# A change to a kernel

A Trainium2 kernel in Tile for eight cores. Each change is traced through the code before it is run; then its result is given, and at the end why.

## The inputs

From the reference program:

~~~python
kernel_name = 'mk_macaron_d1_jaxref_r4_090946'
~~~

The reference program's inputs, by name, type and shape, before any split over the cores:

~~~text
L0_attn_x: bfloat16 [16, 512, 256]
L0_attn_Wq: bfloat16 [256, 256]
L0_attn_bq: bfloat16 [256]
L0_attn_Wk: bfloat16 [256, 256]
L0_attn_bk: bfloat16 [256]
L0_attn_Wv: bfloat16 [256, 256]
L0_attn_bv: bfloat16 [256]
L0_attn_Wf: bfloat16 [256, 256]
L0_attn_bf: bfloat16 [256]
L0_ffn_router_w: bfloat16 [256, 16]
L0_ffn_wg_r: bfloat16 [16, 256, 64]
L0_ffn_wu_r: bfloat16 [16, 256, 64]
L0_ffn_wd_r: bfloat16 [16, 64, 256]
L0_ffn_wg_s: bfloat16 [2, 256, 128]
L0_ffn_wu_s: bfloat16 [2, 256, 128]
L0_ffn_wd_s: bfloat16 [2, 128, 256]
~~~

## The kernel

This version passes the check below.

~~~python
import numpy as np
import concourse.bass as bass
import concourse.tile as tile
from concourse import mybir
from concourse.libnrt import ArmIdentity
from concourse.kernels.custom_comms.operand import get_peer_info
F32 = mybir.dt.float32
I32 = mybir.dt.int32
F16 = mybir.dt.float16
BF16 = mybir.dt.bfloat16
ALU = mybir.AluOpType
ACTF = mybir.ActivationFunctionType
AX = mybir.AxisListType
ENG = mybir.EngineType
NB = 2
NT = 4
D = 256
NE = 16
H = 16
HD = 16
EPS = 1e-5
def input_shard_spec():
    return {"L0_attn_x": (("core_a", "core_b", "hbm"), None, None)}
def _tables():
    base = 24.0 ** (1.0 / 8)
    slopes = (1.0 / base ** np.arange(1, 9, dtype=np.float32)).astype(np.float32)
    c = np.zeros((128, 2, 4, 512), np.float32)
    pos = np.arange(512, dtype=np.float32)
    tile_of = pos // 128
    upper = (pos % 128) >= 64
    for g in range(4):
        for h4 in range(4):
            h = g * 4 + h4
            fwd = h < 8
            s = 4.0 * float(slopes[h % 8]) * (1.0 if fwd else -1.0)
            hi = float(np.float16(s))
            lo = float(np.float16(s - hi))
            r = 32 * h4 + 16
            c[r, 0, g] = hi
            c[r + 1, 0, g] = lo
            c[r + 2, 0, g] = pos
            c[r + 3, 0, g] = pos
            c[r, 1, g] = pos
            c[r + 1, 1, g] = pos
            c[r + 2, 1, g] = -hi
            c[r + 3, 1, g] = -lo
            for kt in range(4):
                here = tile_of == kt
                qm = here & (~upper if fwd else upper)
                km = here & (upper if fwd else ~upper)
                c[r + 4 + kt, 0, g] = np.where(qm, -1600.0, 0.0)
                c[r + 4 + kt, 1, g] = np.where(km, 1.0, 0.0)
    return c.reshape(128, 4096).astype(np.float16)
def kernel(tc, ins, outs):
    nc = tc.nc
    x_in = ins["L0_attn_x"]
    out = outs[0]
    V, S, G, T = nc.vector, nc.scalar, nc.gpsimd, nc.tensor
    from contextlib import ExitStack
    with ExitStack() as es:
        ep = es.enter_context
        cp = ep(tc.sbuf_pool(name="const", bufs=1))
        wk = ep(tc.sbuf_pool(name="work", bufs=2))
        big = ep(tc.psum_pool(name="big", bufs=3))
        msc = ep(tc.psum_pool(name="msc", bufs=2))
        dr = ep(tc.tile_pool(name="dram", bufs=2, space=bass.MemoryType.DRAM))
        x_bf = cp.tile([128, NB, NT, D], BF16, name="x_bf")
        nc.sync.dma_start(out=x_bf[:, 0], in_=x_in[0].rearrange("(t p) d -> p t d", p=128))
        nc.sync.dma_start(out=x_bf[:, 1], in_=x_in[1].rearrange("(t p) d -> p t d", p=128))
        warm = cp.tile([128, 1], F32, name="warm")
        V.memset(warm[:], 0.0)
        S.activation(warm[:], warm[:], ACTF.Silu)
        const = nc.inline_tensor(_tables(), name="attn_tables")
        idc = nc.inline_tensor(np.eye(128, dtype=np.float16), name="ident_tab")
        identh = cp.tile([128, 128], F16, name="identh")
        nc.scalar.dma_start(out=identh[:], in_=idc[:])
        wr = cp.tile([128, 2, NE], BF16, name="wr")
        nc.scalar.dma_start(out=wr[:], in_=ins["L0_ffn_router_w"].rearrange("(k p) e -> p k e", p=128))
        idc32 = nc.inline_tensor(np.eye(128, dtype=np.float32), name="ident32_tab")
        identf = cp.tile([128, 128], F32, name="identf")
        nc.scalar.dma_start(out=identf[:], in_=idc32[:])
        identb = cp.tile([128, 128], BF16, name="identb")
        V.tensor_copy(identb[:], identh[:])
        wgs = cp.tile([128, 2, 2, 128], BF16, name="wgs")
        wus = cp.tile([128, 2, 2, 128], BF16, name="wus")
        for n in range(2):
            nc.sync.dma_start(out=wgs[:, :, n], in_=ins["L0_ffn_wg_s"][n].rearrange("(k p) m -> p k m", p=128))
            nc.sync.dma_start(out=wus[:, :, n], in_=ins["L0_ffn_wu_s"][n].rearrange("(k p) m -> p k m", p=128))
        wg = cp.tile([128, 2, NE, 64], BF16, name="wg")
        wu = cp.tile([128, 2, NE, 64], BF16, name="wu")
        for q in range(2):
            e0, e1 = 8 * q, 8 * q + 8
            for k in range(2):
                nc.sync.dma_start(out=wg[:, k, e0:e1], in_=ins["L0_ffn_wg_r"][e0:e1, k * 128:(k + 1) * 128].rearrange("e p m -> p e m"))
                nc.sync.dma_start(out=wu[:, k, e0:e1], in_=ins["L0_ffn_wu_r"][e0:e1, k * 128:(k + 1) * 128].rearrange("e p m -> p e m"))
        wds = cp.tile([128, 2, D], BF16, name="wds")
        nc.sync.dma_start(out=wds[:], in_=ins["L0_ffn_wd_s"].rearrange("n m d -> m n d"))
        wd = cp.tile([128, 8, D], BF16, name="wd")
        nc.sync.dma_start(out=wd[:], in_=ins["L0_ffn_wd_r"].rearrange("(j w) m d -> (w m) j d", w=2))
        bqk = cp.tile([128, 2, 4], BF16, name="bqk")
        avgm = cp.tile([128, 128], BF16, name="avgm")
        V.memset(avgm[:], 1.0 / D)
        pw = msc.tile([128, NE], F32, name="pw", tag="m")
        for k in range(2):
            T.matmul(pw[:], avgm[:], wr[:, k], start=(k == 0), stop=(k == 1))
        wrc = cp.tile([128, 2, NE], F32, name="wrc")
        for k in range(2):
            V.tensor_tensor(wrc[:, k], wr[:, k], pw[:], op=ALU.subtract)
        xr = [cp.tile([128, NT, D], F32, name=f"xr{b}") for b in range(NB)]
        vv = [cp.tile([128, NT, H, HD + 1], F16, name=f"vv{b}") for b in range(NB)]
        yb = [cp.tile([128, NT, D], BF16, name=f"yb{b}") for b in range(NB)]
        recv = [dr.tile([7, 128, NT, D], BF16, name=f"recv{b}", bufs=1) for b in range(NB)]
        def stats(src, s):
            st = wk.tile([128, NT, 6], F32, name="st" + s, bufs=1)
            mv = wk.tile([128, NT, 2], F32, name="mv" + s, bufs=1)
            ve = wk.tile([128, NT], F32, name="ve" + s, bufs=1)
            rs = wk.tile([128, NT], F32, name="rs" + s, bufs=1)
            for t in range(NT):
                V.bn_stats(st[:, t], src[:, t])
                V.bn_aggr(mv[:, t], st[:, t])
            V.tensor_scalar_add(ve[:], mv[:, :, 1], EPS)
            nt = wk.tile([128, NT], F32, name="nt" + s, bufs=1)
            V.tensor_scalar(rs[:].bitcast(I32), ve[:].bitcast(I32), -0.5, float(0x5F3759DF), op0=ALU.mult, op1=ALU.add)
            for _ in range(3):
                V.scalar_tensor_tensor(nt[:], rs[:], 1.0, rs[:], op0=ALU.mult, op1=ALU.mult)
                V.tensor_tensor(nt[:], nt[:], ve[:], op=ALU.mult)
                V.tensor_scalar(nt[:], nt[:], -0.5, 1.5, op0=ALU.mult, op1=ALU.add)
                V.tensor_tensor(rs[:], rs[:], nt[:], op=ALU.mult)
            return mv, rs
        def ln(src, s, mr=None):
            mv, rs = mr or stats(src, s)
            hi = wk.tile([128, NT, D], F16, name="xh" + s, bufs=1)
            ps = msc.tile([128, NT, 2, 128], F16, name="pst", tag="m")
            for t in range(NT):
                V.tensor_scalar(hi[:, t], src[:, t], mv[:, t, 0:1], rs[:, t:t + 1], op0=ALU.subtract, op1=ALU.mult)
                for k in range(2):
                    T.transpose(ps[:, t, k], hi[:, t, k * 128:(k + 1) * 128], identh[:])
            xt = wk.tile([128, 2, NT * 128], F16, name=f"xt{s}", bufs=1)
            S.copy(xt[:].rearrange("p k (t n) -> p k t n", t=NT), ps[:].rearrange("p t k n -> p k t n"))
            return xt
        def router(src, s, rs):
            xf = wk.tile([128, NT, 2, 128], F32, name="xf", bufs=1)
            if src.dtype == F32:
                ps = big.tile([128, NT, 2, 128], F32, name="psr", tag="b")
            else:
                ps = big.tile([128, NT, 2, 128], src.dtype, name="psr2", tag="b")
            for t in range(NT):
                for k in range(2):
                    T.transpose(ps[:, t, k], src[:, t, k * 128:(k + 1) * 128], (identf if src.dtype == F32 else identb)[:])
            S.copy(xf[:].rearrange("p t k n -> p (t k n)"), ps[:].rearrange("p t k n -> p (t k n)"))
            pl = msc.tile([128, NT, NE], F32, name="pl", tag="m")
            for t in range(NT):
                for k in range(2):
                    T.matmul(pl[:, t], xf[:, t, k], wrc[:, k], start=(k == 0), stop=(k == 1))
            lg = wk.tile([128, NT, NE], F32, name="lg")
            V.tensor_tensor(lg[:], pl[:], rs[:].unsqueeze(2).to_broadcast([128, NT, NE]), op=ALU.mult)
            top = wk.tile([128, NT, 8], F32, name="top")
            for t in range(NT):
                V.max(top[:, t], lg[:, t])
            e = wk.tile([128, NT, NE], F32, name="e")
            V.tensor_tensor(e[:], lg[:], top[:, :, 0:1].to_broadcast([128, NT, NE]), op=ALU.subtract)
            if src.dtype == F32:
                S.activation(e[:], e[:], ACTF.Exp)
            else:
                S.activation(e[:], e[:], ACTF.Tanh, scale=0.5)
                em = wk.tile([128, NT, NE], F32, name="em")
                V.tensor_scalar(em[:], e[:], -1.0, 1.0, op0=ALU.mult, op1=ALU.add)
                V.reciprocal(em[:], em[:])
                V.scalar_tensor_tensor(e[:], e[:], 1.0, em[:], op0=ALU.add, op1=ALU.mult)
            mk = wk.tile([128, NT, NE], F32, name="mk")
            V.tensor_tensor(mk[:], lg[:], top[:, :, 1:2].to_broadcast([128, NT, NE]), op=ALU.is_ge)
            V.tensor_tensor(mk[:], mk[:], e[:], op=ALU.mult)
            ss = wk.tile([128, NT], F32, name="ss")
            dn = wk.tile([128, NT], F32, name="dn")
            V.reduce_sum(ss[:], e[:], axis=AX.X)
            V.reduce_sum(dn[:], mk[:], axis=AX.X)
            V.scalar_tensor_tensor(dn[:], ss[:], 1e-9, dn[:], op0=ALU.mult, op1=ALU.add)
            V.reciprocal(dn[:], dn[:])
            cm = wk.tile([128, NT, NE], F16, name="cm")
            V.tensor_tensor(cm[:], mk[:], dn[:].unsqueeze(2).to_broadcast([128, NT, NE]), op=ALU.mult)
            pc = msc.tile([16, NT * 128], F16, name="pc", tag="m")
            for t in range(NT):
                T.transpose(pc[:, t * 128:(t + 1) * 128], cm[:, t], identh[:])
            ct = wk.tile([16, NT * 128], F16, name="ct")
            V.tensor_copy(ct[:], pc[:])
            cd = dr.tile([NE, NT * 128], F16, name="cd")
            nc.sync.dma_start(out=cd[:], in_=ct[:])
            cb = wk.tile([128, 8, NT * 128], F16, name="cb")
            cv = cd[:].rearrange("(j w) n -> w j n", w=2)
            for w in range(2):
                last = nc.sync.dma_start(out=cb[64 * w:64 * w + 64], in_=cv[w].partition_broadcast(64))
            return cb, last
        def ffn_pre(b, src):
            mr = stats(src, f"{b}")
            cb = router(src, f"{b}", mr[1])
            return ln(src, f"{b}", mr), cb
        def ffn_gu(xh, cbl, silu):
            cb = cbl[0]
            hh = wk.tile([128, 10, 512], F16, name="hh")
            for j in range(10):
                pg = big.tile([128, 2, 512], F32, name="pg", tag="b")
                for u in range(2):
                    for k in range(2):
                        if j < 2:
                            w = (wgs, wus)[u][:, k, j]
                        else:
                            w = (wg, wu)[u][:, k, 2 * (j - 2):2 * (j - 2) + 2].rearrange("p e m -> p (e m)")
                        T.matmul(pg[:, u], w, xh[:, k], start=(k == 0), stop=(k == 1))
                th = wk.tile([128, 512], F32, name="th")
                if silu:
                    S.activation(th[:], pg[:, 0], ACTF.Silu)
                else:
                    S.activation(th[:], pg[:, 0], ACTF.Tanh, scale=0.5)
                    V.scalar_tensor_tensor(th[:], th[:], 1.0, pg[:, 0], op0=ALU.add, op1=ALU.mult)
                if j < 2:
                    V.tensor_tensor(hh[:, j], th[:], pg[:, 1], op=ALU.mult)
                else:
                    hp = wk.tile([128, 512], F32, name="hp", bufs=14)
                    V.tensor_tensor(hp[:], th[:], pg[:, 1], op=ALU.mult)
                    G.tensor_tensor(hh[:, j], hp[:], cb[:, j - 2], op=ALU.mult)
            return hh
        def ffn_down(hh, src, dst, silu):
            for t in range(NT):
                pd = msc.tile([128, 512], F32, name="pd", tag="m")
                for j in range(10):
                    w = wds[:, j] if j < 2 else wd[:, j - 2]
                    T.matmul(pd[:, :D], hh[:, j, t * 128:(t + 1) * 128], w, start=(j == 0), stop=(j == 9))
                V.scalar_tensor_tensor(dst[:, t], pd[:, :D], 0.5 if silu else 0.25, src[:, t], op0=ALU.mult, op1=ALU.add)
        def attn(b):
            xh = ln(xr[b], f"{b}")
            G.tensor_tensor(xr[b][:], xr[b][:], btot[:].unsqueeze(1).to_broadcast([128, NT, D]), op=ALU.add)
            qk = [wk.tile([128, 4, 512], F16, name=f"qk{i}") for i in range(2)]
            def proj(g):
                for i in range(2):
                    pq = msc.tile([128, 512], F32, name="pq", tag="m")
                    for k in range(2):
                        T.matmul(pq[:], wqk[:, i, k, g].rearrange("p h d -> p (h d)"), xh[:, k], start=(k == 0), stop=(k == 1))
                    V.scalar_tensor_tensor(qk[i][:, g], pq[:], bq32[:, i, g:g + 1], ctab[:, i, g], op0=ALU.add, op1=ALU.add)
            def vproj():
                for t in range(NT):
                    pv = msc.tile([128, 512], F32, name="pv", tag="m")
                    for k in range(2):
                        T.matmul(pv[:, :D], xh[:, k, t * 128:(t + 1) * 128], wraw[:, 2, k], start=(k == 0), stop=(k == 1))
                    S.copy(vv[b][:, t, :, 0:HD], pv[:, :D].rearrange("p (h d) -> p h d", h=H))
            ao = wk.tile([128, NT, D], F16, name="ao")
            def scores(g):
                fwd = g < 2
                pts = [None] * NT
                for i, kts in enumerate(((0,), (1, 3), (2,)) if fwd else ((3,), (2, 0), (1,))):
                    spans = []
                    o = 0
                    for kt in kts:
                        n0 = kt * 128 if fwd else 0
                        n = 512 - kt * 128 if fwd else (kt + 1) * 128
                        spans.append((kt, o, n0, n))
                        o += n
                    pt = wk.tile([128, 4, o], BF16, name=f"pt{i}", bufs=3)
                    for hp in range(2):
                        sc = big.tile([128, 2, 512], F32, name="sc", tag="b")
                        for kt, o0, n0, n in spans:
                            for h2 in range(2):
                                r = 32 * (hp * 2 + h2)
                                T.matmul(
                                    sc[:, h2, o0:o0 + n],
                                    qk[1][r:r + 32, g, kt * 128:(kt + 1) * 128],
                                    qk[0][r:r + 32, g, n0:n0 + n],
                                    start=True, stop=True,
                                )
                        S.activation(pt[:, 2 * hp:2 * hp + 2], sc[:, :, :o], ACTF.Exp, scale=0.25)
                    for kt, o0, n0, n in spans:
                        dg = o0 if fwd else o0 + n - 128
                        G.affine_select(
                            out=pt[:, :, dg:dg + 128], in_=pt[:, :, dg:dg + 128],
                            compare_op=ALU.is_ge, fill=0.0, base=0,
                            pattern=[[0, 4], [1 if fwd else -1, 128]],
                            channel_multiplier=-1 if fwd else 1,
                        )
                        pts[kt] = (pt, n0 - o0)
                return pts
            def pv_(g, pts):
                fwd = g < 2
                pa = msc.tile([128, NT, 4, HD + 1], F32, name="pa", tag="m")
                for t in range(NT):
                    kts = list(range(t + 1)) if fwd else list(range(t, NT))
                    for h4 in range(4):
                        for i, kt in enumerate(kts):
                            pt, n0 = pts[kt]
                            T.matmul(
                                pa[:, t, h4], pt[:, h4, t * 128 - n0:t * 128 - n0 + 128], vv[b][:, kt, g * 4 + h4],
                                start=(i == 0), stop=(i == len(kts) - 1),
                            )
                rz = wk.tile([128, NT, 4], F32, name="rz")
                V.reciprocal(rz[:], pa[:, :, :, HD])
                V.tensor_tensor(
                    ao[:, :, g * 64:(g + 1) * 64].rearrange("p t (h d) -> p t h d", h=4),
                    pa[:, :, :, 0:HD], rz[:].unsqueeze(3).to_broadcast([128, NT, 4, HD]), op=ALU.mult,
                )
            proj(0)
            yield
            prev = None
            for g in range(4):
                cur = scores(g)
                if g < 3:
                    proj(g + 1)
                if g == 0:
                    vproj()
                if prev is not None:
                    pv_(g - 1, prev)
                prev = cur
                yield
            pv_(3, prev)
            pt_ = msc.tile([128, 2, NT, 128], F16, name="pat", tag="m")
            for k in range(2):
                for t in range(NT):
                    T.transpose(pt_[:, k, t], ao[:, t, k * 128:(k + 1) * 128], identh[:])
            at = wk.tile([128, 2, 512], F16, name="at")
            S.copy(at[:].rearrange("p k n -> p (k n)"), pt_[:].rearrange("p k t n -> p (k t n)"))
            for t in range(NT):
                po = msc.tile([128, 512], F32, name="po", tag="m")
                for k in range(2):
                    T.matmul(po[:, :D], at[:, k, t * 128:(t + 1) * 128], wraw[:, 3, k], start=(k == 0), stop=(k == 1))
                V.tensor_tensor(xr[b][:, t], po[:, :D], xr[b][:, t], op=ALU.add)
        pre = [ffn_pre(b, x_bf[:, b]) for b in range(NB)]
        hh0 = ffn_gu(*pre[0], True)
        ffn_down(hh0, x_bf[:, 0], xr[0], True)
        G.memset(bqk[:], 0.0)
        with tc.issue_after(pre[0][1][1].ins):
            wraw = cp.tile([128, 4, 2, D], BF16, name="wraw")
            for i, n in enumerate("qkvf"):
                nc.sync.dma_start(out=wraw[:, i], in_=ins["L0_attn_W" + n].rearrange("(k p) d -> p k d", p=128))
            for i, n in enumerate("qk"):
                src = ins["L0_attn_b" + n].rearrange("(g h d) -> h d g", g=4, h=4)
                for h4 in range(4):
                    nc.sync.dma_start(out=bqk[32 * h4:32 * h4 + 16, i], in_=src[h4])
            bv = cp.tile([128, 2, 1], BF16, name="bv")
            nc.sync.dma_start(out=bv[:], in_=ins["L0_attn_bv"].rearrange("(k p o) -> p k o", p=128, o=1))
            bfr = cp.tile([1, D], BF16, name="bfr")
            nc.sync.dma_start(out=bfr[:], in_=ins["L0_attn_bf"].rearrange("(o d) -> o d", o=1))
            ctab = cp.tile([128, 2, 4, 512], F16, name="ctab")
            nc.sync.dma_start(out=ctab[:].rearrange("p i g n -> p (i g n)"), in_=const[:])
        for b in range(NB):
            G.memset(vv[b][:, :, :, HD:HD + 1], 1.0)
        onesb = cp.tile([1, 128], BF16, name="onesb")
        G.memset(onesb[:], 1.0)
        wqk = cp.tile([128, 2, 2, 4, 4, 32], BF16, name="wqk")
        G.memset(wqk[:], 0.0)
        for i in range(2):
            for k in range(2):
                G.tensor_copy(
                    wqk[:, i, k, :, :, 0:16],
                    wraw[:, i, k].rearrange("p (g h d) -> p g h d", g=4, h=4),
                )
        bq32 = cp.tile([128, 2, 4], F32, name="bq32")
        G.tensor_copy(bq32[:], bqk[:])
        btot = cp.tile([128, D], F32, name="btot")
        bvb = cp.tile([128, 2, 128], BF16, name="bvb")
        G.tensor_copy(bvb[:], bv[:].to_broadcast([128, 2, 128]))
        pb = msc.tile([128, 512], F32, name="pb", tag="m")
        for k in range(2):
            T.matmul(pb[:, :D], bvb[:, k], wraw[:, 3, k], start=(k == 0), stop=False)
        T.matmul(pb[:, :D], onesb[:], bfr[:], start=False, stop=True)
        V.tensor_copy(btot[:], pb[:, :D])
        at0, at1 = attn(0), attn(1)
        next(at0)
        hh1 = ffn_gu(*pre[1], True)
        ffn_down(hh1, x_bf[:, 1], xr[1], True)
        for a in (at0, at1, at0, at1, at0, at1, at0, at1):
            next(a)
        for _ in at0:
            pass
        pre0 = ffn_pre(0, xr[0])
        for _ in at1:
            pass
        pres = [pre0, ffn_pre(1, xr[1])]
        where = {}
        for k in range(256):
            a = ArmIdentity(k, n=256)
            where[(k // 128, a.logical)] = a
        with tc.collective(replica_groups=[list(range(8))], shared_outs=[r[:] for r in recv], sems=NB) as cc:
            hhs = []
            for b in range(NB):
                hhs.append(ffn_gu(*pres[b], b == 1))
            for b in range(NB):
                ffn_down(hhs[b], xr[b], yb[b], b == 1)
                nc.sync.dma_start(out=out[b].rearrange("(t p) d -> p t d", p=128), in_=yb[b][:])
                for arm in tc.SwitchCoreId([ENG.Pool, ENG.SP], n=256):
                    r = arm.logical % 8
                    if r:
                        dst = where[(int(arm) // 128, arm.logical - r)]
                        p = get_peer_info(arm.pa, dst.pa)
                        cc.remote_dma(
                            recv[b][r - 1], yb[b][:], remote_sem=cc.sems[b],
                            pid=p.peer_pid, routing_id=p.peer_routing_id, dma_engine_mask=p.peer_dma_mask,
                        )
                    else:
                        if b == 0:
                            cc.wait_entry_barrier(synchronizes=[recv[0][:]])
                        inc = 0
                        for q in range(1, 8):
                            src = where[(int(arm) // 128, arm.logical + q)]
                            inc += get_peer_info(src.pa, arm.pa).peer_dma_mask.bit_count()
                        cc.wait_inc(cc.sems[b], inc, acquire=[recv[b][:]])
                        for q in range(1, 8):
                            nc.sync.dma_start(
                                out=out[2 * q + b].rearrange("(t p) d -> p t d", p=128), in_=recv[b][q - 1],
                            )
~~~

## The check

Each version is built for the chip and then run in the instruction-level simulator with its race detector on. The run must end, and the outputs must be finite and agree with the reference within bounds. A version can fail by a data race, a semaphore race, a deadlock, NaN or inf, wrong values, a read of memory that it has not written, or a refusal by the build. The simulator fills memory that was never written with NaN and refuses most reads of bytes that still belong to an earlier tile. Tile gives a tile its slot at its first write; tiles of one tag take their slots in the order in which the code first writes them, while other ready work may be reordered; a deadlock over slots is found when the kernel is built.

## Change 1, to the kernel above

~~~diff
--- before.py
+++ after.py
@@ -79,8 +79,6 @@
         idc32 = nc.inline_tensor(np.eye(128, dtype=np.float32), name="ident32_tab")
         identf = cp.tile([128, 128], F32, name="identf")
         nc.scalar.dma_start(out=identf[:], in_=idc32[:])
-        identb = cp.tile([128, 128], BF16, name="identb")
-        V.tensor_copy(identb[:], identh[:])
         wgs = cp.tile([128, 2, 2, 128], BF16, name="wgs")
         wus = cp.tile([128, 2, 2, 128], BF16, name="wus")
         for n in range(2):
@@ -98,14 +96,6 @@
         wd = cp.tile([128, 8, D], BF16, name="wd")
         nc.sync.dma_start(out=wd[:], in_=ins["L0_ffn_wd_r"].rearrange("(j w) m d -> (w m) j d", w=2))
         bqk = cp.tile([128, 2, 4], BF16, name="bqk")
-        avgm = cp.tile([128, 128], BF16, name="avgm")
-        V.memset(avgm[:], 1.0 / D)
-        pw = msc.tile([128, NE], F32, name="pw", tag="m")
-        for k in range(2):
-            T.matmul(pw[:], avgm[:], wr[:, k], start=(k == 0), stop=(k == 1))
-        wrc = cp.tile([128, 2, NE], F32, name="wrc")
-        for k in range(2):
-            V.tensor_tensor(wrc[:, k], wr[:, k], pw[:], op=ALU.subtract)
         xr = [cp.tile([128, NT, D], F32, name=f"xr{b}") for b in range(NB)]
         vv = [cp.tile([128, NT, H, HD + 1], F16, name=f"vv{b}") for b in range(NB)]
         yb = [cp.tile([128, NT, D], BF16, name=f"yb{b}") for b in range(NB)]
@@ -127,10 +117,10 @@
                 V.tensor_scalar(nt[:], nt[:], -0.5, 1.5, op0=ALU.mult, op1=ALU.add)
                 V.tensor_tensor(rs[:], rs[:], nt[:], op=ALU.mult)
             return mv, rs
-        def ln(src, s, mr=None):
-            mv, rs = mr or stats(src, s)
+        def ln(src, s):
+            mv, rs = stats(src, s)
             hi = wk.tile([128, NT, D], F16, name="xh" + s, bufs=1)
-            ps = msc.tile([128, NT, 2, 128], F16, name="pst", tag="m")
+            ps = msc.tile([128, NT, 2, 128], F16, name="pst", tag="m", bufs=2)
             for t in range(NT):
                 V.tensor_scalar(hi[:, t], src[:, t], mv[:, t, 0:1], rs[:, t:t + 1], op0=ALU.subtract, op1=ALU.mult)
                 for k in range(2):
@@ -138,22 +128,30 @@
             xt = wk.tile([128, 2, NT * 128], F16, name=f"xt{s}", bufs=1)
             S.copy(xt[:].rearrange("p k (t n) -> p k t n", t=NT), ps[:].rearrange("p t k n -> p k t n"))
             return xt
-        def router(src, s, rs):
-            xf = wk.tile([128, NT, 2, 128], F32, name="xf", bufs=1)
-            if src.dtype == F32:
-                ps = big.tile([128, NT, 2, 128], F32, name="psr", tag="b")
-            else:
-                ps = big.tile([128, NT, 2, 128], src.dtype, name="psr2", tag="b")
-            for t in range(NT):
-                for k in range(2):
-                    T.transpose(ps[:, t, k], src[:, t, k * 128:(k + 1) * 128], (identf if src.dtype == F32 else identb)[:])
-            S.copy(xf[:].rearrange("p t k n -> p (t k n)"), ps[:].rearrange("p t k n -> p (t k n)"))
-            pl = msc.tile([128, NT, NE], F32, name="pl", tag="m")
-            for t in range(NT):
-                for k in range(2):
-                    T.matmul(pl[:, t], xf[:, t, k], wrc[:, k], start=(k == 0), stop=(k == 1))
+        def router(b, src):
+            mv, rs = stats(src, f"{b}")
+            xh = wk.tile([128, 2, 512], F16, name=f"xt{b}", bufs=1)
+            xl = wk.tile([128, 2, 512], F16, name="xl", bufs=1)
+            pl = msc.tile([128, NT, NE], F32, name="pl", tag="m", bufs=2)
+            for h in range(2):
+                ps = msc.tile([128, 2, 2, 128], F32, name="psr", tag="m", bufs=2)
+                for i in range(2):
+                    t = 2 * h + i
+                    xn = wk.tile([128, D], F32, name="xn", bufs=4)
+                    V.tensor_scalar(xn[:], src[:, t], mv[:, t, 0:1], rs[:, t:t + 1], op0=ALU.subtract, op1=ALU.mult)
+                    for k in range(2):
+                        T.transpose(ps[:, k, i], xn[:, k * 128:(k + 1) * 128], identf[:])
+                hv = xh[:, :, 256 * h:256 * h + 256]
+                S.copy(hv, ps[:].rearrange("p k i n -> p k (i n)"))
+                V.tensor_tensor(xl[:, :, 256 * h:256 * h + 256], ps[:].rearrange("p k i n -> p k (i n)"), hv, op=ALU.subtract)
+            for t in range(NT):
+                n = 0
+                for part in (xh, xl):
+                    for k in range(2):
+                        T.matmul(pl[:, t], part[:, k, t * 128:(t + 1) * 128], wr[:, k], start=(n == 0), stop=(n == 3))
+                        n += 1
             lg = wk.tile([128, NT, NE], F32, name="lg")
-            V.tensor_tensor(lg[:], pl[:], rs[:].unsqueeze(2).to_broadcast([128, NT, NE]), op=ALU.mult)
+            V.tensor_copy(lg[:], pl[:])
             top = wk.tile([128, NT, 8], F32, name="top")
             for t in range(NT):
                 V.max(top[:, t], lg[:, t])
@@ -178,7 +176,7 @@
             V.reciprocal(dn[:], dn[:])
             cm = wk.tile([128, NT, NE], F16, name="cm")
             V.tensor_tensor(cm[:], mk[:], dn[:].unsqueeze(2).to_broadcast([128, NT, NE]), op=ALU.mult)
-            pc = msc.tile([16, NT * 128], F16, name="pc", tag="m")
+            pc = msc.tile([16, NT * 128], F16, name="pc", tag="m", bufs=2)
             for t in range(NT):
                 T.transpose(pc[:, t * 128:(t + 1) * 128], cm[:, t], identh[:])
             ct = wk.tile([16, NT * 128], F16, name="ct")
@@ -189,39 +187,41 @@
             cv = cd[:].rearrange("(j w) n -> w j n", w=2)
             for w in range(2):
                 last = nc.sync.dma_start(out=cb[64 * w:64 * w + 64], in_=cv[w].partition_broadcast(64))
-            return cb, last
+            return xh, (cb, last)
         def ffn_pre(b, src):
-            mr = stats(src, f"{b}")
-            cb = router(src, f"{b}", mr[1])
-            return ln(src, f"{b}", mr), cb
-        def ffn_gu(xh, cbl, silu):
+            return router(b, src)
+        def ffn_gu(xh, cbl, silu, wide):
             cb = cbl[0]
             hh = wk.tile([128, 10, 512], F16, name="hh")
             for j in range(10):
-                pg = big.tile([128, 2, 512], F32, name="pg", tag="b")
+                if wide and j % 3:
+                    pr = big.tile([128, 2, 512], F32, name="pg", tag="sc", bufs=2)
+                    pg = [pr[:, 0], pr[:, 1]]
+                else:
+                    pg = [big.tile([128, 512], F32, name="pg" + n, tag="p" + n)[:] for n in "gu"]
                 for u in range(2):
                     for k in range(2):
                         if j < 2:
                             w = (wgs, wus)[u][:, k, j]
                         else:
                             w = (wg, wu)[u][:, k, 2 * (j - 2):2 * (j - 2) + 2].rearrange("p e m -> p (e m)")
-                        T.matmul(pg[:, u], w, xh[:, k], start=(k == 0), stop=(k == 1))
+                        T.matmul(pg[u], w, xh[:, k], start=(k == 0), stop=(k == 1))
                 th = wk.tile([128, 512], F32, name="th")
                 if silu:
-                    S.activation(th[:], pg[:, 0], ACTF.Silu)
+                    S.activation(th[:], pg[0], ACTF.Silu)
                 else:
-                    S.activation(th[:], pg[:, 0], ACTF.Tanh, scale=0.5)
-                    V.scalar_tensor_tensor(th[:], th[:], 1.0, pg[:, 0], op0=ALU.add, op1=ALU.mult)
+                    S.activation(th[:], pg[0], ACTF.Tanh, scale=0.5)
+                    V.scalar_tensor_tensor(th[:], th[:], 1.0, pg[0], op0=ALU.add, op1=ALU.mult)
                 if j < 2:
-                    V.tensor_tensor(hh[:, j], th[:], pg[:, 1], op=ALU.mult)
+                    V.tensor_tensor(hh[:, j], th[:], pg[1], op=ALU.mult)
                 else:
                     hp = wk.tile([128, 512], F32, name="hp", bufs=14)
-                    V.tensor_tensor(hp[:], th[:], pg[:, 1], op=ALU.mult)
+                    V.tensor_tensor(hp[:], th[:], pg[1], op=ALU.mult)
                     G.tensor_tensor(hh[:, j], hp[:], cb[:, j - 2], op=ALU.mult)
             return hh
         def ffn_down(hh, src, dst, silu):
             for t in range(NT):
-                pd = msc.tile([128, 512], F32, name="pd", tag="m")
+                pd = msc.tile([128, 512], F32, name="pd", tag="m", bufs=2)
                 for j in range(10):
                     w = wds[:, j] if j < 2 else wd[:, j - 2]
                     T.matmul(pd[:, :D], hh[:, j, t * 128:(t + 1) * 128], w, start=(j == 0), stop=(j == 9))
@@ -232,13 +232,13 @@
             qk = [wk.tile([128, 4, 512], F16, name=f"qk{i}") for i in range(2)]
             def proj(g):
                 for i in range(2):
-                    pq = msc.tile([128, 512], F32, name="pq", tag="m")
+                    pq = msc.tile([128, 512], F32, name="pq", tag="m", bufs=2)
                     for k in range(2):
                         T.matmul(pq[:], wqk[:, i, k, g].rearrange("p h d -> p (h d)"), xh[:, k], start=(k == 0), stop=(k == 1))
                     V.scalar_tensor_tensor(qk[i][:, g], pq[:], bq32[:, i, g:g + 1], ctab[:, i, g], op0=ALU.add, op1=ALU.add)
             def vproj():
                 for t in range(NT):
-                    pv = msc.tile([128, 512], F32, name="pv", tag="m")
+                    pv = msc.tile([128, 512], F32, name="pv", tag="m", bufs=2)
                     for k in range(2):
                         T.matmul(pv[:, :D], xh[:, k, t * 128:(t + 1) * 128], wraw[:, 2, k], start=(k == 0), stop=(k == 1))
                     S.copy(vv[b][:, t, :, 0:HD], pv[:, :D].rearrange("p (h d) -> p h d", h=H))
@@ -256,7 +256,7 @@
                         o += n
                     pt = wk.tile([128, 4, o], BF16, name=f"pt{i}", bufs=3)
                     for hp in range(2):
-                        sc = big.tile([128, 2, 512], F32, name="sc", tag="b")
+                        sc = big.tile([128, 2, 512], F32, name="sc", tag="sc", bufs=2)
                         for kt, o0, n0, n in spans:
                             for h2 in range(2):
                                 r = 32 * (hp * 2 + h2)
@@ -279,7 +279,7 @@
                 return pts
             def pv_(g, pts):
                 fwd = g < 2
-                pa = msc.tile([128, NT, 4, HD + 1], F32, name="pa", tag="m")
+                pa = msc.tile([128, NT, 4, HD + 1], F32, name="pa", tag="m", bufs=2)
                 for t in range(NT):
                     kts = list(range(t + 1)) if fwd else list(range(t, NT))
                     for h4 in range(4):
@@ -309,19 +309,19 @@
                 prev = cur
                 yield
             pv_(3, prev)
-            pt_ = msc.tile([128, 2, NT, 128], F16, name="pat", tag="m")
+            pt_ = msc.tile([128, 2, NT, 128], F16, name="pat", tag="m", bufs=2)
             for k in range(2):
                 for t in range(NT):
                     T.transpose(pt_[:, k, t], ao[:, t, k * 128:(k + 1) * 128], identh[:])
             at = wk.tile([128, 2, 512], F16, name="at")
             S.copy(at[:].rearrange("p k n -> p (k n)"), pt_[:].rearrange("p k t n -> p (k t n)"))
             for t in range(NT):
-                po = msc.tile([128, 512], F32, name="po", tag="m")
+                po = msc.tile([128, 512], F32, name="po", tag="m", bufs=2)
                 for k in range(2):
                     T.matmul(po[:, :D], at[:, k, t * 128:(t + 1) * 128], wraw[:, 3, k], start=(k == 0), stop=(k == 1))
                 V.tensor_tensor(xr[b][:, t], po[:, :D], xr[b][:, t], op=ALU.add)
         pre = [ffn_pre(b, x_bf[:, b]) for b in range(NB)]
-        hh0 = ffn_gu(*pre[0], True)
+        hh0 = ffn_gu(*pre[0], True, True)
         ffn_down(hh0, x_bf[:, 0], xr[0], True)
         G.memset(bqk[:], 0.0)
         with tc.issue_after(pre[0][1][1].ins):
@@ -355,31 +355,31 @@
         btot = cp.tile([128, D], F32, name="btot")
         bvb = cp.tile([128, 2, 128], BF16, name="bvb")
         G.tensor_copy(bvb[:], bv[:].to_broadcast([128, 2, 128]))
-        pb = msc.tile([128, 512], F32, name="pb", tag="m")
+        pb = msc.tile([128, 512], F32, name="pb", tag="m", bufs=2)
         for k in range(2):
             T.matmul(pb[:, :D], bvb[:, k], wraw[:, 3, k], start=(k == 0), stop=False)
         T.matmul(pb[:, :D], onesb[:], bfr[:], start=False, stop=True)
         V.tensor_copy(btot[:], pb[:, :D])
         at0, at1 = attn(0), attn(1)
         next(at0)
-        hh1 = ffn_gu(*pre[1], True)
+        hh1 = ffn_gu(*pre[1], True, True)
         ffn_down(hh1, x_bf[:, 1], xr[1], True)
-        for a in (at0, at1, at0, at1, at0, at1, at0, at1):
+        for a in (at0, at0, at1, at0, at0):
             next(a)
         for _ in at0:
             pass
-        pre0 = ffn_pre(0, xr[0])
+        pres = [ffn_pre(0, xr[0])]
         for _ in at1:
             pass
-        pres = [pre0, ffn_pre(1, xr[1])]
         where = {}
         for k in range(256):
             a = ArmIdentity(k, n=256)
             where[(k // 128, a.logical)] = a
         with tc.collective(replica_groups=[list(range(8))], shared_outs=[r[:] for r in recv], sems=NB) as cc:
             hhs = []
-            for b in range(NB):
-                hhs.append(ffn_gu(*pres[b], b == 1))
+            hhs.append(ffn_gu(*pres[0], False, False))
+            pres.append(ffn_pre(1, xr[1]))
+            hhs.append(ffn_gu(*pres[1], True, True))
             for b in range(NB):
                 ffn_down(hhs[b], xr[b], yb[b], b == 1)
                 nc.sync.dma_start(out=out[b].rearrange("(t p) d -> p t d", p=128), in_=yb[b][:])
~~~

### Trace

1. Hunks in order.
 - Setup: `identb`, `avgm`, the `pw` PSUM tile and `wrc` go.
 - `ln`: takes no `mr`; `pst` gets `bufs=2` on tag "m".
 - `router`: rewritten. It normalises in F32 (`xn`, 4 buffers), transposes into `psr` on tag "m", splits into F16 `xh` (name `xt{b}`) and `xl`, and runs four matmuls per token tile into `pl` against `wr`.
 - `pc` gets `bufs=2`; `router` returns `xh, (cb, last)`.
 - `ffn_gu`: gains `wide`. PSUM comes either from tag "sc" (`[128, 2, 512]`, `bufs=2`) or from tags "pg" and "pu" (`[128, 512]`, no `bufs`).
 - `pd`, `pq`, `pv`, `pa`, `pat`, `po`, `pb`: explicit `bufs=2` on "m".
 - `sc`: tag "b" becomes tag "sc", `bufs=2`.
 - Driver: new order of generators and of the last two feed-forward calls.

2. Removed names. Does any line still read `identb`, `avgm` or `wrc`? `identb` was read only in the old transpose line and `wrc` only in the old `pl` matmul; both lines are replaced. `avgm` fed only `pw`. The new `psr` transposes read `identf`, filled by `nc.scalar.dma_start(out=identf[:], in_=idc32[:])`. No dangling name remains.

3. Router arithmetic. The old form subtracted the column mean from the weights and scaled by `rs` afterwards. The new form normalises first: `V.tensor_scalar(xn[:], src[:, t], mv..., rs..., subtract, mult)`, so `pl` is already scaled and `V.tensor_copy(lg[:], pl[:])` is consistent. `xh` is the F16 rounding and `xl = ps - xh`, so xh+xl keeps nearly F32 accuracy. With h=0, tiles t=0 and 1 fill columns 0 to 255; with h=1, t=2 and 3 fill 256 to 511. Every column read by `part[:, k, t * 128:(t + 1) * 128]` has been written.

4. Accumulation in `pl`: for each t, n runs 0, 1, 2, 3, start at n=0 and stop at n=3. Groups for different t use disjoint columns of one bank and are issued one after another. The Trainium skill's PSUM page says a start clears only the bits of the bank, not its data, and no finished group is added to later. The sums hold.

5. Tag "m" in `router`: order of first writes is `psr` (h=0), `psr` (h=1), `pl`, `pc`. `psr` is 2·2·128·4 = 2048 bytes, one bank. `pl` is requested first but written third, so it waits for the first `psr` to be read by `S.copy` and the subtraction. Neither of these needs `pl`. Does this make a cycle? No.

6. Slot reuse of `xt0` and `xt1` (`bufs=1`). `pre[1]` fills `xt1`, and `hh1` reads it; `at1` is first advanced after `hh1` in the driver, so `ln(xr[1], "1")` rewrites it after its last reader. `xt0` is read by `hh0` before `next(at0)`. The later `ffn_pre(0, ...)` comes after `at0` has run out. The last `ffn_pre(1, ...)` comes after `at1` has run out. Order closes these.

7. Generators. `at0` yields once after `proj(0)` and four times in the loop, five yields. `next(at0)` plus four entries in `(at0, at0, at1, at0, at0)` makes five, and `for _ in at0` runs the tail. `at1` takes one `next` and then the rest. `pre[0][1][1]` is now `(cb, last)[1]`, which is `last`; `ffn_gu(*pre[0], True, True)` gets four arguments. Signatures match.

8. PSUM space, per partition. Limit: 8 banks of 2 KiB. Pool lines are untouched by the diff, since the first hunk begins at line 79: `big = ep(tc.psum_pool(name="big", bufs=3))` and `msc = ep(tc.psum_pool(name="msc", bufs=2))`.
 Before: tag "b" 3 slots × 4096 bytes = 6 banks; tag "m" 2 × 1 bank = 2. Total 8, exactly full.

9. After, in `big`:
 - tag "sc": `[128, 2, 512]` F32 = 4096 bytes, `bufs=2`: 4 banks.
 - tag "pg": `big.tile([128, 512], F32, name="pg" + n, tag="p" + n)` with n="g": 2048 bytes, one bank. No `bufs` is given, so the pool's 3 apply: 3 banks.
 - tag "pu": likewise 3 banks.
 `big` is 10 banks, `msc` 2: 12 banks, 24 KiB against 16 KiB.

10. Could some line bring this down? The explicit `bufs=2` stands on "sc" and on every `msc` tile, but not on "pg" or "pu". Could the two branches of `ffn_gu` never both occur? With `wide=True`, j = 0, 3, 6, 9 take "pg"/"pu" and j = 1, 2, 4, 5, 7, 8 take "sc"; all three tags are used in the first call. With one buffer for "pg" and "pu" the sum would be 1+1+4+2 = 8, but the pool line says 3. Is the name `pg` on the "sc" tile a shared tag? Its tag is explicitly "sc", so it is apart. Both pools stay open in the same `ExitStack` to the end of the kernel, so neither gives back banks to the other. The excess stands.

11. Remaining places. SBUF: `xf` (4096), `identb` (256), `avgm` (256) and `wrc` (128) go; `xl` (2048) and `xn` (4 × 1024) come, about 1.4 KiB of growth. Operands: `psr` is read by ScalarE and VectorE, and no GpSimd instruction touches PSUM. `xl`'s subtraction has one PSUM input and one SBUF input, which is legal. F16 moving data with BF16 weights appears in the `wds` matmuls as well as in the new `wr` ones, neither operand being fp32. The collective section still uses the same `cc.sems[b]` waits, and the added `ffn_pre(1, ...)` within it uses only local tiles and DRAM `cd`.

12. Weighing: the arithmetic, the slot order and the driver order close. The PSUM demand of 12 banks against 8 does not depend on any schedule and is met when the build places the pools, before any simulation. The forecast is a refusal by the build for lack of PSUM space.

Verdict before the run: the build refuses it (chance of passing: 4 in 100).

### Result

The version was refused by the build.

~~~text
ValueError: Not enough space for pool "big" with 20 kb per partition, max_allocated=0 in MemoryType.PSUM. There was 8 banks left
Pool allocated at kernel.py:74
~~~

## Trying a fix

Step 9 found it: the message's 20 kb for pool "big" are its 10 banks, against the 8 banks left. Tags "pg" and "pu" inherit `bufs=3`. One slot for each, as step 10 counted, brings "big" to 6 banks and leaves 2 for `msc`.

~~~diff
--- before.py
+++ after.py
@@ -199,5 +199,5 @@
                     pg = [pr[:, 0], pr[:, 1]]
                 else:
-                    pg = [big.tile([128, 512], F32, name="pg" + n, tag="p" + n)[:] for n in "gu"]
+                    pg = [big.tile([128, 512], F32, name="pg" + n, tag="p" + n, bufs=1)[:] for n in "gu"]
                 for u in range(2):
                     for k in range(2):
~~~

PSUM becomes 4 + 1 + 1 + 2 = 8 banks, exactly full. With one slot, the next `pg` waits only for the activation and vector reads of the previous one, which need no later PSUM tile, so no slot cycle arises. SBUF comes to roughly 195 of 208 KiB. What remains is a fault that the refusal hid, in the new router or in the `ffn_pre` inside the collective; neither shows one on reading. Chance of passing: 90 in 100.

The patched version passed the check.

The pass confirms that one slot each for "pg" and "pu" lets both pools fit and that no deadlock over slots, race or wrong value lay behind the refusal; the patched version was not run on a chip. The patch cures the fault for the check. It keeps the split into three tags. Opening `big` with `bufs=1` is another place to mend, since "sc" names its own count.

## Why change 1 failed

The deciding rule is that a pool needs, summed over its tags, slots times banks per tile, and that the sum over the open PSUM pools must stay within 8 banks; a tag without its own `bufs` takes the pool's count. It rests on the pool lines, the Trainium skill's PSUM page and the build's message. Before the change "b" was the only tag in `big`, so the default of 3 applied once.

On a chip. The build refuses this version, so no program exists and nothing reaches a chip.

The trace in hindsight. The forecast was right. Steps 9 and 10 decided it, and both hold. Step 12 weighs "12 banks against 8"; the sum is correct, though `big` alone already exceeds 8, and the message names that pool only. Recounting the SBUF figures of step 11: removed 4096 + 256 + 256 + 128 = 4736 bytes, added 2048 + 4096 = 6144, growth 1408 bytes, as stated. One remark in step 11 is false: in the `wds` matmuls and the new `wr` ones the F16 operand (`hh`, `part`) comes first after the output and is therefore the stationary one, while the BF16 weights are the moving operand. The remark's conclusion holds all the same, since the patched version runs the same matmuls. Its pass also bears out, for the check, what steps 2 to 7 concluded, since of the lines they rest on the patch touches none.

To carry over. When a change adds or splits PSUM tags, multiply each tag's banks per tile by its own `bufs`, or by the pool's default where none is given, and compare the sum over all tags of the pools open at the same time with 8 banks.
